# A change to a kernel

A Trainium2 kernel in raw Bass. Each change is traced through the code before it is run; then its result is given, and at the end why.

## The inputs

The reference program's inputs, by name, type and shape:

~~~text
x: float32 [2, 1024, 256]
ctx_1024: float32 [2, 154, 256]
g_xattn: float32 [4]
g_ffn: float32 [4]
L0_xattn_Wq: float32 [256, 256]
L0_xattn_Wk: float32 [256, 256]
L0_xattn_Wv: float32 [256, 256]
L0_xattn_gru_wih: float32 [768, 256]
L0_xattn_gru_whh: float32 [768, 256]
L0_xattn_gru_bih: float32 [768]
L0_xattn_gru_bhh: float32 [768]
L0_xattn_slot_norm_w: float32 [256]
L0_xattn_input_norm_w: float32 [256]
L0_ffn_packed_weight: int32 [16384]
L0_ffn_weight_scale: float32 [1]
L0_ffn_bias: float32 [256]
L1_xattn_wq: float32 [256, 256]
L1_xattn_bq: float32 [256]
L1_xattn_wk: float32 [256, 256]
L1_xattn_bk: float32 [256]
L1_xattn_wv: float32 [256, 256]
L1_xattn_bv: float32 [256]
L1_xattn_wo: float32 [256, 256]
L1_xattn_bo: float32 [256]
L1_ffn_weight: float32 [256, 256]
L1_ffn_aux_weight1: float32 [256, 256]
L1_ffn_aux_weight2: float32 [256, 256]
L1_ffn_bias: float32 [256]
L2_xattn_Wq: float32 [256, 256]
L2_xattn_bq: float32 [256]
L2_xattn_Wk: float32 [256, 256]
L2_xattn_bk: float32 [256]
L2_xattn_Wv: float32 [256, 256]
L2_xattn_bv: float32 [256]
L2_xattn_Wo: float32 [256, 256]
L2_xattn_bo: float32 [256]
L2_ffn_Wr: float32 [8, 256]
L2_ffn_br: float32 [8]
L2_ffn_W1: float32 [8, 1024, 256]
L2_ffn_b1: float32 [8, 1024]
L2_ffn_W2: float32 [8, 256, 1024]
L2_ffn_b2: float32 [8, 256]
L3_xattn_Wq: float32 [256, 256]
L3_xattn_bq: float32 [256]
L3_xattn_Wk: float32 [256, 256]
L3_xattn_bk: float32 [256]
L3_xattn_Wv: float32 [256, 256]
L3_xattn_bv: float32 [256]
L3_ffn_router_w: float32 [32, 256]
L3_ffn_router_bias: float32 [32]
L3_ffn_gate_w: float32 [32, 128, 256]
L3_ffn_up_w: float32 [32, 128, 256]
L3_ffn_down_w: float32 [32, 256, 128]
L3_ffn_sgate_w: float32 [512, 256]
L3_ffn_sup_w: float32 [512, 256]
L3_ffn_sdown_w: float32 [256, 512]
~~~

## The kernel

This version passes the check below. Parts that the changes do not touch are left out, as marked.

~~~python
import itertools
from contextlib import ExitStack
import concourse.bass as bass
from concourse import mybir
F32 = mybir.dt.float32
BF16 = mybir.dt.bfloat16
I32 = mybir.dt.int32
U32 = mybir.dt.uint32
ALU = mybir.AluOpType
ACT = mybir.ActivationFunctionType
AX = mybir.AxisListType
P = 128
B, S, D, M = 2, 1024, 256, 154
C = D // P
T = B * S // P
GT = 4
GN = GT * P
G = T // GT
# ... lines 19 to 22 left out
ITERS = 3
H, HD = 16, 16
# ... lines 25 to 30 stand in the diff
ROUND = 1.5 * 2 ** 23
LN_EPS, RMS_EPS = 1e-5, 1e-6
RSQRT_MAGIC = 0x5F3759DF
NEWTON = 3
class Chain:
    def __init__(self, eng, sem, per_turn=0, turn=0):
        self.eng, self.sem, self.n = eng, sem, 0
        self.base, self.per_turn = turn * per_turn, per_turn
    def step(self, ins):
        ins.then_inc(self.sem, 1)
        self.n += 1
    def settle(self, n=None):
        self.eng.wait_ge(self.sem, self.base + (self.n if n is None else n))
    def close(self):
        assert self.n == self.per_turn, (self.n, self.per_turn)
class Series:
    def __init__(self, sem, totals):
        self.sem, self.base, n = sem, {}, 0
# ... lines 49 to 51 left out
    def at(self, stage, n):
        return self.sem, self.base[stage] + n
class Alternate:
    def __init__(self, even, odd):
        self.series = even, odd
    def of(self, stage):
        return self.series[stage % 2].sem
    def at(self, stage, n):
        return self.series[stage % 2].at(stage, n)
def weight(ap):
    return ap.rearrange("(c p) n -> p c n", p=P)
def build(nc, d, out, last_stage):
    ctx = ExitStack()
    with ctx:
        def sb(name, shape, dt=F32):
            return ctx.enter_context(nc.sbuf_tensor(name, shape, dt))
        def sem(name):
            return ctx.enter_context(nc.semaphore(name))
        def series(name, totals):
            return Series(sem(name), totals)
        psum = ctx.enter_context(nc.psum_tensor("psum", [P, 8, 512], F32))
        bank = [psum[:, i] for i in range(8)]
        x_tok = sb("x_tok", [P, T, D])
        ident = sb("ident", [P, P])
        ones = sb("ones", [P, P])
        ctxT = sb("ctxT", [P, C, BM])
        tanh_g = sb("tanh_g", [P, 8])
        arena = sb("arena", [P, 32768])
        used = [0]
        def carve(cols, *shape, at=None):
            if at is None:
                at = used[0]
# ... lines 84 to 90 stand in the diff
        meanvar = sb("meanvar", [P, 2, GT, 2])
        add_row = sb("add_row", [P, 5, D])
        ident_bf = sb("ident_bf", [P, P], BF16)
        scrap = sb("scrap", [P, 64])
# ... lines 95 to 98 left out
        nwt = sb("nwt", [P, 2, 3, T])
# ... lines 100 to 162 left out
        shift_ln = sb("shift_ln", [P, G, GT])
# ... lines 164 to 192 left out
        probs6T = carve(2 * GN).rearrange("p (u n) -> p u n", u=2)
        probs6R = carve(2 * GN).rearrange("p (u n) -> p u n", u=2)
# ... lines 195 to 204 left out
        tanh_s = xq[:].rearrange("p u n -> p (u n)").bitcast(F32).rearrange("p (u n) -> p u n", u=2)
        xnT_more = arena[:, 28672:28672 + 1024].rearrange("p (c n) -> p c n", c=C)
# ... lines 207 to 214 stand in the diff
        qhidT = arena[:, 30720:31744].rearrange("p (u n) -> p u n", u=2)
        gathered7 = arena[:, 0:T * K4 * D].rearrange("p (t k d) -> p t k d", t=T, k=K4)
        before = sb("before", [P, P], BF16)
        upto = sb("upto", [P, 2, 32], BF16)
# ... lines 219 to 225 stand in the diff
            at = [0]
            def part(cols, dt=F32):
# ... lines 228 to 230 left out
            route[s_] = dict(
                E=E_, K=K_, NT=NT_,
                logits=part(T * E_).rearrange("p (t e) -> p t e", t=T),
                top=part(T * 8).rearrange("p (t k) -> p t k", k=8),
                index=part(T * 8, U32).rearrange("p (t k) -> p t k", k=8),
# ... lines 236 to 240 left out
                picked=part(T * E_).rearrange("p (t e) -> p t e", t=T),
                slot=part(T * K_).rearrange("p (t k) -> p t k", k=K_),
                slot_i=part(T * K_, I32).rearrange("p (t k) -> p t k", k=K_),
                start=part(2 * E_),
                share=part(T * K_).rearrange("p (t k) -> p t k", k=K_) if K_ > 1 else None,
                total=part(2 * T) if K_ > 1 else None,
                count=part(4),
                count_i=part(2, I32),
                tiles_b=part(P // 2, BF16),
                passed=part(NT_ // 2, BF16),
                expert=part(NT_, I32) if s_ == 7 else sb(f"expert{s_}", [1, NT_], I32)[:],
# ... lines 252 to 257 stand in the diff
                            ("query", 1, 1)))
            for k in range(16):
# ... lines 260 to 263 left out
            for n in range(SLOTS):
                yield from slot(n)
            n = SLOTS - 1
            yield from (("back", n, 0), ("back", n, 1), ("project", n, 0), ("project", n, 1))
        def slot(n):
# ... lines 269 to 279 left out
            def settle(*op):
                return [op] if settled is not None else []
# ... lines 282 to 331 left out
        ring, emptied_by = {}, []
# ... lines 333 to 350 left out
        xq_ready = sem("xq_ready")
# ... lines 352 to 369 left out
        zeroed = sem("zeroed")
# ... lines 371 to 374 left out
        ranks_done, count_done, tiles_ready, start_done, slots_ready, passed_ready, expert_done, expert_ready = (
            series(k, {s: 1 for s in (5, 7)}) for k in (
# ... lines 377 to 382 stand in the diff
        hpre_copied, h_act = sem("hpre_copied"), sem("h_act")
        gathered5_in = [sem(f"gathered5_in{g}") for g in range(G)]
        (shares_shifted, shares_exp, shared_hid, shared_done, shared_added, shared_down, shared_tanh, qtanh_ready,
         qgate_ready, qhid_ready, qhidT_ready, w7_loaded) = (
# ... lines 387 to 393 stand in the diff
        scored6, scores_read6, max_ready6, exp_ready6, turned6, main_copied6, rest_copied6, pv_done6 = (
            sem(k) for k in ("scored6", "scores_read6", "max_ready6", "exp_ready6", "turned6", "main_copied6",
# ... lines 396 to 426 left out
        gate_done = {k: sem(f"gate_{k}_done") for k in ("hn", "r", "z", "xn")}
        gate_read = {k: sem(f"gate_{k}_read") for k in ("hn", "r", "z", "xn")}
        cand_ready = sem("cand_ready")
        slotsT_ready = sem("slotsT_ready")
# ... lines 431 to 438 stand in the diff
            pool.memset(ones_bf[:], 1.0).then_inc(route_consts, 1)
            pool.iota(iota_e[:], [[1, 32]], base=0, channel_multiplier=0,
                      allow_small_or_imprecise_dtypes=True).then_inc(route_consts, 1)
            pool.iota(iota_n[:], [[1, 96]], base=0, channel_multiplier=0,
                      allow_small_or_imprecise_dtypes=True).then_inc(route_consts, 1)
            pool.wait_ge(route_consts, 2)
            pool.affine_select(before[:], ones_bf[:], [[1, P]], ALU.is_gt, 0.0, base=0,
                               channel_multiplier=-1).then_inc(route_consts, 1)
            pool.affine_select(upto[:, 0], ones_bf[:, 0:32], [[1, 32]], ALU.is_gt, 0.0, base=0,
                               channel_multiplier=-1).then_inc(route_consts, 1)
            pool.affine_select(upto[:, 1], ones_bf[:, 0:32], [[1, 32]], ALU.is_ge, 0.0, base=0,
                               channel_multiplier=-1).then_inc(route_consts, 1)
# ... lines 451 to 486 left out
        def route_scalar(act, s):
            for g in range(G):
                if g >= 2 and s == 5:
                    act.wait_ge(*logits_done.at(s, g - 1))
                elif g >= 2:
                    act.wait_ge(*x_done.at(6, G))
                copy_turned(act, s, g, place(s, g))
        def route_vector(dve, ch, s, br):
# ... lines 495 to 497 left out
            for g in range(G):
                ts_ = slice(g * GT, (g + 1) * GT)
                dve.wait_ge(*logits_done.at(s, g + 1))
                dve.tensor_tensor(r["logits"][:, ts_], bank[2 + g % 2][:, 0:GT * E].rearrange("p (t e) -> p t e", t=GT),
                                  br.unsqueeze(1).broadcast_to([P, GT, E]), ALU.add).then_inc(logits_read.sem, 1)
# ... lines 503 to 547 left out
                ch.step(dve.tensor_tensor(r["picked"], r["hot"][:, :, k], r["place"], ALU.mult))
                ch.settle()
                ch.step(dve.tensor_reduce(r["slot"][:, :, k], r["picked"], AX.X, ALU.add))
                ch.settle()
            dve.tensor_copy(r["slot_i"], r["slot"]).then_inc(slots_ready.sem, 1)
# ... lines 553 to 562 left out
            dve.tensor_copy(r["expert"][0:1, 0:names.shape[1]], names).then_inc(expert_ready.sem, 1)
        def scatter_gpsimd(pool, s, xs):
# ... lines 565 to 574 stand in the diff
            ch.step(dve.tensor_tensor(share, top, top[:, :, 0:1].broadcast_to([P, T, K4]), ALU.subtract))
            ch.settle()
            dve.tensor_copy(total[:, T:T + 1], gain(7)).then_inc(shares_shifted, 1)
            dve.wait_ge(shares_exp, 1)
            ch.step(dve.tensor_reduce(total[:, 0:T], share, AX.X, ALU.add))
            ch.settle()
            ch.step(dve.reciprocal(total[:, 0:T], total[:, 0:T]))
            ch.settle()
# ... lines 583 to 588 stand in the diff
                if k >= 2:
                    pe.wait_ge(shared_hid, k - 1)
                for j, w in enumerate((sgate, sup)):
# ... lines 592 to 613 left out
        def shared_scalar(act, groups):
            if groups[0] == 0:
                act.wait_ge(shares_shifted, 1)
                act.activation(route[7]["share"], route[7]["share"], ACT.Exp).then_inc(shares_exp, 1)
            for k in range(4 * groups[0], 4 * groups[-1] + 4):
                act.wait_ge(shared_done, k + 1)
                act.activation(tanh_s[:, k % 2], bank[2 * (k % 2)], ACT.Tanh, scale=0.5).then_inc(shared_tanh, 1)
        def shared_vector(dve, ch, groups):
            def add(g):
                for half in range(2):
                    dve.wait_ge(shared_down, 2 * g + half + 1)
                    t0 = g * GT + 2 * half
                    xs = x_tok[:, t0:t0 + 2].rearrange("p t d -> p (t d)")
                    dve.scalar_tensor_tensor(xs, bank[6 + half], gain(7), xs, ALU.mult, ALU.add).then_inc(shared_added, 1)
# ... lines 628 to 638 left out
            add(groups[-1])
        def quads_sync(sp):
# ... lines 641 to 666 stand in the diff
                word = pe.value_load(ex[0:1, bass.ds(q, 1)], min_val=0, max_val=E4 ** 4 - 1)
                return [(word >> (5 * t)) & (E4 - 1) for t in range(4)]
            def turn_in(u, turn):
                pe.wait_ge(*in_loaded[u].at(7, 16 * turn + 16))
                for c in range(C):
                    for t in range(4):
                        ins = pe.transpose(bank[c][:, t * P:(t + 1) * P], qin[:, u, t, c * P:(c + 1) * P], ident[:])
                    ins.then_inc(in_turned.sem, 1)
            def hidden(q, u, experts):
                pe.wait_ge(*inT_ready.at(7, 2 * q + 2))
                for t, e in enumerate(experts):
                    for c in range(C):
                        ins = pe.matmul(bank[2 + t // 2][:, (t % 2) * 2 * F4:(t % 2 + 1) * 2 * F4],
                                        qinT[:, u, c, t * P:(t + 1) * P],
# ... lines 681 to 688 left out
            def output(q, u, experts, first=False):
                if not first:
                    pe.wait_ge(*out_ready.at(7, q))
# ... lines 692 to 696 left out
            def step(q, u, turn, first=False):
                now, ahead = experts_of(q), experts_of(q + 1)
                hidden(q + 1, 1 - u, ahead)
                turn_in(u, turn)
                output(q, u, now, first)
                turn_hidden(q + 1, 1 - u)
# ... lines 703 to 718 left out
        def quads_scalar(act):
            def copy_in(q, u):
                for c in range(C):
                    act.wait_ge(*in_turned.at(7, 2 * q + c + 1))
                    act.activation(qinT[:, u, c], bank[c], ACT.Copy).then_inc(inT_ready.sem, 1)
            def tanh_gate(q, u):
                act.wait_ge(*hidden_done.at(7, q + 1))
                gate = psum[:, 2:4].rearrange("p b (t w n) -> p (b t) w n", t=2, w=2)[:, :, 0]
                act.activation(qtanh[:, u], gate, ACT.Tanh, scale=0.5).then_inc(qtanh_ready, 1)
# ... lines 728 to 734 left out
            with act.Fori(0, NQ // 2 - 1) as j:
# ... lines 736 to 739 left out
            tanh_gate(NQ - 1, 1)
            copy_hidden(NQ - 1, 1)
        def quads_vector(dve):
            up = psum[:, 2:4].rearrange("p b (t w n) -> p (b t) w n", t=2, w=2)[:, :, 1]
            gate = psum[:, 2:4].rearrange("p b (t w n) -> p (b t) w n", t=2, w=2)[:, :, 0]
            def hidden(q, u):
                dve.wait_ge(qtanh_ready, q + 1)
# ... lines 747 to 795 stand in the diff
            def store(i, u):
                sp.dma_start(ys5[bass.ds(i * P, P), :], yout[:, u]).then_inc(stored[u].sem, 16)
            sp.wait_ge(*scattered.at(5, T * 16))
            load(0, 0)
            load(1, 1)
            def step(q, u, first=False):
                sp.wait_ge(*in_turned.at(5, q + 1))
                load(q + 2, u)
                if not first:
                    sp.wait_ge(*out_ready.at(5, q))
                    store(q - 1, 1 - u)
            step(0, 0, first=True)
# ... lines 808 to 811 left out
            for q in range(NT2 - 3, NT2):
                sp.wait_ge(*out_ready.at(5, q + 1))
                store(q, q % 2)
        def expert_tiles_tensor(pe):
            ex = route[5]["expert"]
            def turn_in(u, turn):
                pe.wait_ge(*in_loaded[u].at(5, 16 * turn + 16))
# ... lines 819 to 848 left out
            def step(i, u, turn):
                now, ahead = expert_of(i), expert_of(i + 1)
                hidden(i + 1, 1 - u, ahead)
                turn_in(u, turn)
                output(i, u, now)
                turn_hidden(i + 1, 1 - u)
# ... lines 855 to 890 left out
        def expert_tiles_vector(dve):
            ex = route[5]["expert"]
            def copy_hidden(i, u):
                dve.wait_ge(*hidden_done.at(5, i + 1))
                dve.tensor_copy(hpre[:, u], psum[:, 2:4].rearrange("p b n -> p (b n)")).then_inc(hpre_copied, 1)
            def copy_out(i, u):
                e = dve.value_load(ex[0:1, bass.ds(i, 1)], min_val=0, max_val=E2 - 1)
                dve.wait_ge(*out_done.at(5, i + 1))
                dve.tensor_tensor(yout[:, u], bank[6 + u][:, 0:D], b2row[:, bass.ds(e * D, D)], ALU.add).then_inc(out_ready.sem, 1)
            dve.wait_ge(w5_loaded, 4 * 16)
            dve.wait_ge(*expert_ready.at(5, 1))
            dve.wait_ge(*scattered.at(5, T * 16))
            def steps(j):
                copy_hidden(2 * j + 1, 1)
                dve.wait_ge(*stored[0].at(5, 16 * j))
# ... lines 906 to 974 left out
        def single_context_vector(dve, ch):
            dve.wait_ge(w6_loaded, 4 * 16)
            for k in range(3):
                dve.tensor_reduce(max6[:, k:k + 1], w6[:, k].rearrange("p c n -> p (c n)"), AX.X, ALU.max,
                                  apply_absolute_value=True).then_inc(max_found, 1)
# ... lines 980 to 1065 left out
        def single_vector(dve, ch):
# ... lines 1067 to 1080 left out
            def finish(g):
# ... lines 1082 to 1095 left out
                for t in range(GT):
                    dve.wait_ge(pv_done6, 2 * g + t // 2 + 1)
                    xs = x_tok[:, g * GT + t]
                    ins = dve.scalar_tensor_tensor(xs, bank[6 + t // 2][:, (t % 2) * D:(t % 2 + 1) * D], col6[:, u, 3, t:t + 1],
                                                   xs, ALU.mult, ALU.add)
                    if t == GT - 1:
                        ins.then_inc(x_done.of(6), 1)
# ... lines 1103 to 1135 left out
        def layer_norm_parts(dve, ch, s, g):
# ... lines 1137 to 1142 left out
            for t in range(GT):
                ch.step(dve.bn_aggr(meanvar[:, u, t], stats[:, u, t]))
# ... lines 1145 to 1148 left out
            ch.step(dve.tensor_scalar(v, meanvar[:, u, :, 1], LN_EPS, None, ALU.add))
# ... lines 1150 to 1153 left out
            if s in (3, 4):
                dve.scalar_tensor_tensor(shift_ln[:, g], meanvar[:, u, :, 0], -1.0, y, ALU.mult, ALU.mult)
                dve.tensor_copy(scale_ln[:, g], y).then_inc(ln_ready[s], 1)
# ... lines 1157 to 1163 stand in the diff
                k = ch.n
                yield True
# ... lines 1166 to 1169 left out
        def run(parts, between=()):
# ... lines 1171 to 1189 left out
        def slot_iterations_gpsimd(pool):
            pool.wait_ge(*xnT_ready.at(0, G * C))
            pool.sem_inc(h_ready, 8)
            def squares(turn, q, first=False):
                pool.wait_ge(h_ready, turn * 8 + 2 * q + 2)
                if not first:
                    pool.wait_ge(ms_ready, turn * G + q - 1)
# ... lines 1197 to 1211 left out
        def mha_rows_gpsimd(pool, l):
# ... lines 1213 to 1217 left out
            pool.tensor_tensor(row, row, gain(2 + 2 * l).broadcast_to([P, D]), ALU.mult).then_inc(cvec_ready.sem, 1)
# ... lines 1219 to 1249 left out
        def add_row_gpsimd(pool, s, k, g):
            pool.wait_ge(*xn_ready.at(s, g + 1))
            xs = x_tok[:, g * GT:(g + 1) * GT]
            pool.tensor_tensor(xs, xs, add_row[:, k].unsqueeze(1).broadcast_to([P, GT, D]), ALU.add).then_inc(row_added.sem, 1)
# ... lines 1254 to 1452 left out
        def mha_tensor(pe):
# ... lines 1454 to 1459 left out
            def turn(n, c):
# ... lines 1461 to 1607 left out
        def slot_iterations_scalar(act):
            act.wait_ge(c_rms, 2)
            with act.Fori(0, ITERS) as it:
# ... lines 1611 to 1619 left out
                def gates(q, o):
                    j = 2 * q + o
                    for k, dst, bias, fn in (("hn", gate_u, 5, ACT.Identity), ("r", gate_r, 0, ACT.Tanh),
# ... lines 1623 to 1626 left out
                        act.activation(dst[:, o], bank[dict(hn=4, r=5, z=6)[k]][:], fn, bias=bsum[:, bias, o:o + 1],
                                       scale=0.5).then_inc(gate_read[k], 1)
                def candidate(q, o):
                    j = 2 * q + o
                    act.wait_ge(gate_read["xn"], it * 8 + j + 1)
                    act.activation(cand[:, o], cand[:, o], ACT.Tanh, bias=vec0[:, BIH + 2, o:o + 1]).then_inc(cand_ready, 1)
# ... lines 1633 to 1645 left out
        def ternary_scalar(act):
            for g in range(G):
                if g >= 2:
                    act.wait_ge(*project_ready.at(1, g - 1))
                for c in range(C):
                    act.wait_ge(*turned.at(1, g * C + c + 1))
                    act.activation(qT[:, g % 2, c, 0:GN], bank[c].bitcast(BF16)[:, 0:GN], ACT.Copy).then_inc(xnT_ready.sem, 1)
        def mha_constants_scalar(act):
            act.wait_ge(*x_done.at(0, G))
            act.wait_ge(masks_made, 2)
            act.wait_ge(consts_made, 1)
            act.activation(neg_bf.rearrange("p t (j q) -> p (t j) q", j=4)[:, :, 12:],
                           ones[:, 0:20].unsqueeze(1).broadcast_to([P, 4 * GT, 20]), ACT.Copy, scale=0.0).then_inc(ctx_made, 1)
            rests = ctxR.rearrange("p c b (q m) -> p (c b q) m", q=4)
            act.activation(rests[:, :, MR:], ones[:, 0:32 - MR].unsqueeze(1).broadcast_to([P, 4 * C * B, 32 - MR]), ACT.Copy,
                           scale=0.0)
# ... lines 1662 to 1683 left out
            act.activation(vals.rearrange("p l b r j n -> p (l b r j) n")[:, :, HD:],
                           ones[:, 0:HD].unsqueeze(1).broadcast_to([P, 32 * B, HD]), ACT.Copy).then_inc(ctx_made, 1)
            act.wait_ge(ctx_made, 4)
        def mha_context_scalar(act, l, part):
            k0, k1, v0, v1 = (bank[k] for k in ((2, 3, 4, 5) if l == 0 else (0, 1, 2, 3)))
            if part == 0:
                for o, src in enumerate((k0, k1)):
                    act.wait_ge(*context_done.at(l, o + 1))
                    for b in range(B):
                        for h in range(2):
                            ins = act.activation(keys[:, l, o, b, h, 0:M], src[:, b * M:(b + 1) * M], ACT.Identity,
                                                 bias=kbias[:, l, o, h:h + 1], scale=mask16[:, h:h + 1])
# ... lines 1696 to 1711 left out
        def mha_scalar(act):
# ... lines 1713 to 1715 left out
            def turn(n, c):
                src = filled(("turn", n, c))
                act.activation(xnT[:, 0, c], src, ACT.Copy).then_inc(ring_emptied["scalar"], 1)
            def query(n, o):
                src = filled(("query", n, o))
                act.activation(qhT[:, n % 3, o], src, ACT.Identity,
                               bias=vmha[:, n // G, 0, o:o + 1]).then_inc(ring_emptied["scalar"], 1)
            def shift(n):
                src = filled(("shift", n))
                act.activation(negT[:, n % 2], src.bitcast(BF16)[:, 0:GN], ACT.Copy).then_inc(ring_emptied["scalar"], 1)
            def weigh(n, r):
                act.wait_ge(weigh_done, weighed_at[n, r] + 1)
                act.activation(e_rest if r == 4 else e_head[:, r % 2], psum[:, 0:4], ACT.Exp,
                               scale=HD ** -0.5).then_inc(weighed, 1)
# ... lines 1730 to 1739 left out
                act.wait_ge(*emptied(("tri", g, 1)))
                act.activation(tri_out[:, g % 2], tri_out[:, g % 2], ACT.Tanh).then_inc(tri_tanh, 1)
# ... lines 1742 to 1748 stand in the diff
                if op[0] == "context":
                    mha_context_scalar(act, *op[1:])
                elif op[0] not in ("most", "untangle", "project", "tri", "settle", "rests"):
                    dict(turn=turn, query=query, shift=shift, weigh=weigh, values=values, back=back, tri_turn=tri_turn,
# ... lines 1753 to 1775 left out
        def slot_iterations_vector(dve):
            steps = sem("slot_steps")
            with dve.Fori(0, ITERS) as it:
                ch = Chain(dve, steps, SLOT_STEPS, it)
                def diagonal(q, col, j):
                    if j >= 2:
                        dve.wait_ge(spread_ready, it * 8 + j - 1)
                    dve.tensor_tensor(diag[:, q % 2].rearrange("p (t n) -> p t n", t=GT),
                                      ident[:].unsqueeze(1).broadcast_to([P, GT, P]),
                                      col.unsqueeze(2).broadcast_to([P, GT, P]), ALU.mult).then_inc(diag_ready, 1)
# ... lines 1786 to 1829 left out
                def argument(q, o):
# ... lines 1831 to 1834 left out
                    dve.wait_ge(gate_done["xn"], it * 8 + j + 1)
                    dve.tensor_tensor(cand[:, o], bank[7][:], gate_u[:, o], ALU.add).then_inc(gate_read["xn"], 1)
                def new_slots(q, o):
# ... lines 1838 to 1841 left out
                    dve.wait_ge(gate_done["xn"], it * 8 + 2 * q + 2)
# ... lines 1843 to 1876 left out
                dve.wait_ge(unpacked_ready, k + 1)
                dve.tensor_scalar(tern[:, :, k * 64:(k + 1) * 64], unpacked[:], -1.0, None, ALU.add).then_inc(tern_ready, 1)
# ... lines 1879 to 1885 stand in the diff
            ch.step(dve.tensor_scalar(top, top, 1e-5, None, ALU.max))
            k = ch.n
            yield
            ch.settle(k)
            ch.step(dve.reciprocal(scale, top))
# ... lines 1891 to 1893 left out
            ch.step(dve.tensor_scalar(scale, scale, 127.0, None, ALU.mult))
            ch.step(dve.tensor_scalar(back, top, wscale[:], 1.0 / 127.0, ALU.mult, ALU.mult))
            k = ch.n
            yield
# ... lines 1898 to 1915 stand in the diff
                for k in (2 * g, 2 * g + 1):
                    dve.wait_ge(slotsT_ready, k + 1)
                    xs = x_tok[:, 2 * k:2 * k + 2].rearrange("p t d -> p (t d)")
                    ins = dve.scalar_tensor_tensor(xs, bank[k], gain(0), xs, ALU.mult, ALU.add)
                    if k % 2:
                        ins.then_inc(x_done.of(0), 1)
# ... lines 1922 to 1929 left out
        def next_norm_parts(dve, ch, s, g):
            if s < last_stage:
                dve.wait_ge(*x_done.at(s, g + 1))
                yield from layer_norm_parts(dve, ch, s + 1, g)
        def ternary_vector(dve, ch):
            def finish(g):
                dve.wait_ge(*project_ready.at(1, g + 1))
                dve.wait_ge(*row_added.at(1, g + 1))
                for t in range(GT):
                    xs = x_tok[:, g * GT + t]
                    ins = dve.scalar_tensor_tensor(xs, bank[4 + 2 * (g % 2) + t // 2][:, (t % 2) * D:(t % 2 + 1) * D],
                                                   amax[:, g, 2, t:t + 1], xs, ALU.mult, ALU.add)
                    if t == GT - 1:
                        ins.then_inc(x_done.of(1), 1)
# ... lines 1944 to 1969 left out
        def mha_vector(dve, ch):
# ... lines 1971 to 1974 left out
            def most(n, k):
# ... lines 1976 to 1979 left out
                dve.tensor_reduce(neg[:, n % 2, t, 2 * pair:2 * pair + 2, 2 * c:2 * c + 2],
                                  psum[:, 4:6, 0:2 * M].rearrange("p b (h m) -> p b h m", h=2),
                                  AX.X, ALU.max, negate=True).then_inc(most_found, 1)
# ... lines 1983 to 1989 left out
            def project(n, half):
# ... lines 1991 to 1996 left out
                xs = x_tok[:, t0:t0 + 2].rearrange("p t d -> p (t d)")
                dve.scalar_tensor_tensor(xs, src, gain(s), xs, ALU.mult, ALU.add).then_inc(ring_emptied["vector"], 1)
                if half == 1:
                    dve.wait_ge(*emptied(("project", n, 1)))
                    dve.sem_inc(x_done.of(s), 1)
# ... lines 2002 to 2007 left out
            def settle(g):
                dve.wait_ge(tri_tanh, g + 1)
                xs = x_tok[:, g * GT:(g + 1) * GT].rearrange("p t d -> p (t d)")
                dve.scalar_tensor_tensor(xs, tri_out[:, g % 2], gain(3), xs, ALU.mult, ALU.add).then_inc(x_done.of(3), 1)
                norms[4] = next_norm_parts(dve, ch, 3, g)
# ... lines 2013 to 2033 left out
        def _(sp):
            sp.dma_start(x_tok[:], d["x"].rearrange("(t p) d -> p t d", p=P)).then_inc(x_loaded, 16)
            sp.dma_start(ctxT[:], d["ctxT"].rearrange("(c p) n -> p c n", p=P)).then_inc(ctx_loaded, 16)
            sp.dma_start(tanh_g[:], d["gains"].partition_broadcast(P)).then_inc(gains_loaded, 16)
            for k, name in enumerate(("wq0", "wk0", "wv0")):
# ... lines 2039 to 2044 left out
            for k, name in enumerate(("row1", "row2", "row4", "row6", "row3")):
                sp.dma_start(add_row[:, k], d[name].partition_broadcast(P)).then_inc(rows_loaded, 16)
            for k, name in enumerate(("tri_wT", "tri_a1T", "tri_a2")):
                sp.dma_start(wtri[:, k], weight(d[name])).then_inc(w3_loaded, 16)
# ... lines 2049 to 2057 stand in the diff
                    for k, name in enumerate(("wq", "wk", "wv", "wo")):
                        sp.dma_start(wmha[:, l, k], weight(d[f"{name}{l + 1}"])).then_inc(wmha_loaded[l], 16)
                    sp.dma_start(vmha[:, l], d[f"vec{l + 1}"].rearrange("p (v c) -> p v c", c=C)).then_inc(wmha_loaded[l], 16)
            if last_stage >= 5:
                sp.wait_ge(*x_done.at(3, G))
# ... lines 2063 to 2066 left out
                sp.wait_ge(*x_done.at(4, G))
# ... lines 2068 to 2071 left out
            if last_stage >= 6:
                sp.wait_ge(*out_done.at(5, NT2))
# ... lines 2074 to 2076 left out
            if last_stage >= 7:
                sp.wait_ge(*x_done.at(5, G))
# ... lines 2079 to 2089 left out
            for g in range(G):
                sp.wait_ge(*x_done.at(last_stage, g + 1))
                sp.dma_start(out.rearrange("(t p) d -> p t d", p=P)[:, g * GT:(g + 1) * GT],
                             x_tok[:, g * GT:(g + 1) * GT]).then_inc(out_stored, 16)
            sp.wait_ge(out_stored, G * 16)
        @block.gpsimd
        def _(pool):
            pool.iota(pidx[:, 0:1], [[0, 1]], base=0, channel_multiplier=1).then_inc(masks_made, 1)
            pool.memset(ones[:], 1.0).then_inc(consts_made, 1)
            pool.wait_ge(consts_made, 1)
            pool.affine_select(ident[:], ones[:], [[-1, P]], ALU.is_equal, 0.0, base=0,
                               channel_multiplier=1).then_inc(consts_made, 1)
# ... lines 2102 to 2110 left out
            pool.tensor_tensor(row, row, gain(1).broadcast_to([P, D]), ALU.mult).then_inc(rows_ready, 1)
            row = add_row[:, 3]
            pool.tensor_tensor(row, row, gain(6).broadcast_to([P, D]), ALU.mult).then_inc(rows_ready, 1)
# ... lines 2114 to 2121 left out
                scatter_gpsimd(pool, 5, xs5)
                gather_gpsimd(pool)
# ... lines 2124 to 2131 stand in the diff
            start_slots_tensor(pe)
            context_slots_tensor(pe)
# ... lines 2134 to 2143 left out
            if last_stage >= 5:
                route_tensor(pe, 5, wr5, (w5_loaded, 4 * 16), free=lambda: pe.wait_ge(*x_done.at(4, G)))
# ... lines 2146 to 2149 left out
            if last_stage >= 7:
                route_tensor(pe, 7, wr7, (ws_loaded, 5 * 16), free=lambda: pe.wait_ge(*x_done.at(6, G)))
                shared_tensor(pe, range(G - 1))
                quads_tensor(pe)
                pe.wait_ge(*out_ready.at(7, NQ))
# ... lines 2155 to 2261 left out
~~~

## The check

Each version is built for the chip and then run in the instruction-level simulator with its race detector on. The run must end, and the outputs must be finite and agree with the reference within bounds. A version can fail by a data race, a semaphore race, a deadlock, NaN or inf, wrong values, a read of memory that it has not written, or a refusal by the build. The simulator fills memory that was never written with NaN and refuses most reads of bytes that still belong to an earlier tile.

## Change 1, to the kernel above

~~~diff
--- before.py
+++ after.py
@@ -25,6 +25,8 @@
 E4, K4, F4 = 32, 4, 128
 NT4 = K4 * T + E4
 NQ = NT4 // 4
+EX = 12
+DX = D + EX
 FS = K4 * F4
 E2, F2 = 8, 1024
 NT2 = T + E2
@@ -84,7 +86,7 @@
                 used[0] += cols
             assert at + cols <= 32768
             return arena[:, at:at + cols]
-        xn = sb("xn", [P, G, GT, D])
+        xn = sb("xn", [P, G, GT, DX])
         xq = sb("xq", [P, 2, GT * D], BF16)
         xnT = sb("xnT", [P, 2, C, GN])
         stats = sb("stats", [P, 2, GT, 6])
@@ -207,8 +209,8 @@
         xnT_last = side[:, 3200:3200 + 1024].rearrange("p (c n) -> p c n", c=C)
         hshared = arena[:, 30720:30720 + 2048].rearrange("p (h n) -> p h n", n=GN)
         xn_flat = xn[:].rearrange("p g t d -> p (g t d)")
-        qin = xn_flat[:, 0:2048].rearrange("p (u t d) -> p u t d", u=2, t=4)
-        qinT = xn_flat[:, 2048:4096].rearrange("p (u c n) -> p u c n", u=2, c=C)
+        qin = xn_flat[:, 0:8 * DX].rearrange("p (u t d) -> p u t d", u=2, t=4)
+        qinT = xn_flat[:, 8 * DX:8 * DX + 2048].rearrange("p (u c n) -> p u c n", u=2, c=C)
         qout = xnT[:].rearrange("p u c n -> p (u c n)").rearrange("p (u n) -> p u n", u=2)
         qtanh = arena[:, 28672:29696].rearrange("p (u t n) -> p u t n", u=2, t=4)
         qhid = arena[:, 29696:30720].rearrange("p (u t n) -> p u t n", u=2, t=4)
@@ -219,7 +221,7 @@
         ones_bf = sb("ones_bf", [P, P], BF16)
         iota_e = sb("iota_e", [P, 32])
         iota_n = sb("iota_n", [P, 96])
-        zeros = sb("zeros", [P, D])
+        zeros = sb("zeros", [P, DX])
         route = {}
         for s_, E_, K_, NT_, region in ((5, E2, 1, NT2, xq[:].rearrange("p u n -> p (u n)").bitcast(F32)),
                                       (7, E4, K4, NT4, arena[:, TAIL:28672])):
@@ -252,6 +254,15 @@
                 expert_f=part(NT_) if s_ == 7 else sb(f"expert_f{s_}", [1, NT_])[:])
             assert at[0] <= region.shape[1], at[0]
         SLOTS = 2 * G
+        r7 = route[7]
+        rowid = r7["logits"].rearrange("p t e -> p (t e)")[:, 0:NT4]
+        spare = r7["picked"].rearrange("p t e -> p (t e)")
+        mine = spare[:, 0:32].rearrange("p (u t k) -> p u t k", u=2, t=4)
+        chosen = spare[:, 32:96].rearrange("p (u t w k) -> p u t w k", u=2, t=4, w=2)
+        weight_row = spare[:, 96:112].rearrange("p (u t w) -> p u t w", u=2, t=4)
+        unused_row = spare[:, 128:128 + NT4]
+        no_token = spare[:, 120:128].rearrange("p (u t) -> p u t", u=2)
+        row_i = spare[:, 112:120].bitcast(I32).rearrange("p (u t) -> p u t", u=2)
         def flow():
             yield from (("turn", 0, 0), ("turn", 0, 1), ("query", 0, 0), ("query", 0, 1))
             between = iter((("context", 1, 0), ("turn", 1, 0), ("turn", 1, 1), ("context", 1, 1), ("query", 1, 0),
@@ -377,6 +388,8 @@
                 "ranks_done", "count_done", "tiles_ready", "start_done", "slots_ready", "passed_ready", "expert_done", "expert_ready"))
         scattered = series("scattered", {5: 16 * T, 7: 16 * T * 4})
         in_loaded, stored = ([series(f"{k}{u}", {5: 8 * NT2, 7: 8 * NQ}) for u in range(2)] for k in ("in_loaded", "stored"))
+        selected, chosen_ready, extras_ready, rowid_made = (
+            sem(k) for k in ("selected", "chosen_ready", "extras_ready", "rowid_made"))
         in_turned, inT_ready = (series(k, {5: NT2, 7: 2 * NQ}) for k in ("in_turned", "inT_ready"))
         hidden_done, out_done, out_ready = (series(k, {5: NT2, 7: NQ}) for k in ("hidden_done", "out_done", "out_ready"))
         hidden_turned = series("hidden_turned", {5: 2 * NT2, 7: NQ})
@@ -387,7 +400,8 @@
             sem(k) for k in ("shares_shifted", "shares_exp", "shared_hid", "shared_done", "shared_added", "shared_down",
                              "shared_tanh", "qtanh_ready", "qgate_ready", "qhid_ready", "qhidT_ready", "w7_loaded"))
         ws_loaded = sem("ws_loaded")
-        gathered7_in = [sem(f"gathered7_in{i}") for i in range(G + 1)]
+        gathered7_in = [sem(f"gathered7_in{i}") for i in range(G)]
+        sent7 = [sem(f"sent7_{u}") for u in range(2)]
         w6_loaded, max_found, max_turned, max_diag, max_spread, w6_rounded, kp_done, kp_ready, ctx6_done, ctx6_ready = (
             sem(k) for k in ("w6_loaded", "max_found", "max_turned", "max_diag", "max_spread", "w6_rounded", "kp_done",
                              "kp_ready", "ctx6_done", "ctx6_ready"))
@@ -431,8 +445,8 @@
         x_done = Alternate(series("x_done_even", {s: G for s in (0, 2, 4, 6)}), series("x_done_odd", {s: G for s in (1, 3, 5, 7)}))
         xs5 = nc.dram_tensor("xs5", (NT2 * P, D), F32, kind="Internal").ap()
         ys5 = nc.dram_tensor("ys5", (NT2 * P, D), F32, kind="Internal").ap()
-        xs7 = nc.dram_tensor("xs7", (NT4 * P, D), F32, kind="Internal").ap()
-        ys7 = nc.dram_tensor("ys7", (NT4 * P, D), F32, kind="Internal").ap()
+        xs7 = nc.dram_tensor("xs7", (NT4 * P, DX), F32, kind="Internal").ap()
+        ys7 = nc.dram_tensor("ys7", (1 + T * P * K4 + NT4 * P, D), F32, kind="Internal").ap()
         block = ctx.enter_context(nc.Block())
         def route_constants_gpsimd(pool):
             pool.memset(zeros[:], 0.0).then_inc(route_consts, 1)
@@ -565,10 +579,12 @@
             r = route[s]
             pool.wait_ge(*slots_ready.at(s, 1))
             pool.wait_ge(zeroed, 2 * 16)
+            if s == 7:
+                pool.wait_ge(extras_ready, 2)
             for n in range(T):
                 for k in range(r["K"]):
                     pool.indirect_dma_start(xs, bass.IndirectOffsetOnAxis(r["slot_i"][:, n, k:k + 1].bitcast(U32), 0),
-                                            xn[:, n // GT, n % GT], None).then_inc(scattered.sem, 16)
+                                            xn[:, n // GT, n % GT, 0:xs.shape[1]], None).then_inc(scattered.sem, 16)
         def shares_vector(dve, ch):
             r = route[7]
             top, share, total = r["top"][:, :, 0:K4], r["share"], r["total"]
@@ -583,6 +599,10 @@
             ch.step(dve.tensor_scalar(total[:, 0:T], total[:, 0:T], gain(7), None, ALU.mult))
             ch.settle()
             ch.step(dve.tensor_tensor(share, share, total[:, 0:T].unsqueeze(2).broadcast_to([P, T, K4]), ALU.mult))
+            ch.settle()
+            extras = xn[:].rearrange("p g t d -> p (g t) d")[:, :, D:]
+            ch.step(dve.tensor_copy(extras[:, :, 0:K4], r["slot"]))
+            dve.tensor_copy(extras[:, :, K4:2 * K4], share).then_inc(extras_ready, 1)
         def shared_tensor(pe, groups):
             def hidden(k):
                 g, h = k // 4, k % 4
@@ -641,26 +661,22 @@
             def load(q, u):
                 sp.dma_start(qin[:, u], xs7[bass.ds(q * 4 * P, 4 * P), :].rearrange("(t p) d -> p t d", p=P)
                              ).then_inc(in_loaded[u].sem, 16)
-            def store(q, u):
-                sp.dma_start(ys7[bass.ds(q * 4 * P, 4 * P), :].rearrange("(t p) d -> p t d", p=P),
-                             qout[:, u].rearrange("p (t d) -> p t d", d=D)).then_inc(stored[u].sem, 16)
             sp.wait_ge(*scattered.at(7, T * K4 * 16))
             load(0, 0)
             load(1, 1)
-            def step(q, u, first=False):
+            def step(q, u):
                 sp.wait_ge(*in_turned.at(7, 2 * (q + 1)))
+                sp.wait_ge(selected, q + 1)
                 load(q + 2, u)
-                if not first:
-                    sp.wait_ge(*out_ready.at(7, q))
-                    store(q - 1, 1 - u)
-            step(0, 0, first=True)
-            step(1, 1)
-            with sp.Fori(1, NQ // 2 - 1) as j:
+            with sp.Fori(0, NQ // 2 - 1) as j:
                 step(2 * j, 0)
                 step(2 * j + 1, 1)
-            for q in range(NQ - 3, NQ):
-                sp.wait_ge(*out_ready.at(7, q + 1))
-                store(q, q % 2)
+            for u in range(2):
+                sp.wait_ge(sent7[u], NQ // 2 * 64)
+            for g in range(G):
+                sp.dma_start(gathered7[:, g * GT:(g + 1) * GT],
+                             ys7[1 + g * GN * K4:1 + (g + 1) * GN * K4].rearrange("(t p k) d -> p t k d", p=P, k=K4)
+                             ).then_inc(gathered7_in[g], 16)
         def quads_tensor(pe):
             ex = route[7]["expert"]
             def experts_of(q):
@@ -747,49 +763,71 @@
                 dve.scalar_tensor_tensor(qtanh[:, u], qtanh[:, u], 1.0, gate, ALU.add, ALU.mult).then_inc(qgate_ready, 1)
                 dve.wait_ge(qgate_ready, q + 1)
                 dve.scalar_tensor_tensor(qhid[:, u], qtanh[:, u], 0.5, up, ALU.mult, ALU.mult).then_inc(qhid_ready, 1)
+            def select(q, u, turn):
+                dve.wait_ge(*in_loaded[u].at(7, 16 * turn + 16))
+                extras = qin[:, u, :, D:]
+                four = slice(4 * q, 4 * q + 4) if isinstance(q, int) else bass.ds(q * 4, 4)
+                dve.tensor_tensor(mine[:, u], extras[:, :, 0:K4], rowid[:, four].unsqueeze(2).broadcast_to([P, 4, K4]), ALU.is_equal).then_inc(chosen_ready, 1)
+                dve.wait_ge(chosen_ready, 4 * q + 1)
+                dve.tensor_tensor(chosen[:, u], extras[:, :, K4:].rearrange("p t (w k) -> p t w k", w=2),
+                                  mine[:, u].unsqueeze(2).broadcast_to([P, 4, 2, K4]), ALU.mult).then_inc(chosen_ready, 1)
+                dve.wait_ge(chosen_ready, 4 * q + 2)
+                dve.tensor_reduce(weight_row[:, u], chosen[:, u], AX.X, ALU.add).then_inc(chosen_ready, 1)
+                dve.wait_ge(chosen_ready, 4 * q + 3)
+                dve.scalar_tensor_tensor(no_token[:, u], weight_row[:, u, :, 1], 0.0, unused_row[:, four], ALU.is_equal,
+                                         ALU.mult).then_inc(chosen_ready, 1)
+                dve.wait_ge(chosen_ready, 4 * q + 4)
+                dve.sem_inc(selected, 1)
             def copy_out(q, u):
+                dve.wait_ge(selected, q + 1)
+                dve.tensor_tensor(row_i[:, u], no_token[:, u], weight_row[:, u, :, 1], ALU.add)
                 dve.wait_ge(*out_done.at(7, q + 1))
-                dve.tensor_copy(qout[:, u], psum[:, 6:8].rearrange("p b n -> p (b n)")).then_inc(out_ready.sem, 1)
+                for t in range(4):
+                    ins = dve.tensor_scalar(qout[:, u, t * D:(t + 1) * D], bank[6 + t // 2][:, (t % 2) * D:(t % 2 + 1) * D],
+                                            weight_row[:, u, t, 0:1], None, ALU.mult)
+                ins.then_inc(out_ready.sem, 1)
+            dve.wait_ge(rowid_made, 2)
             hidden(0, 0)
+            select(0, 0, 0)
             hidden(1, 1)
+            select(1, 1, 0)
             copy_out(0, 0)
+            select(2, 0, 1)
             hidden(2, 0)
             copy_out(1, 1)
+            select(3, 1, 1)
             with dve.Fori(1, NQ // 2 - 1) as j:
                 hidden(2 * j + 1, 1)
-                dve.wait_ge(*stored[0].at(7, 16 * j))
+                dve.wait_ge(sent7[0], 64 * j)
                 copy_out(2 * j, 0)
+                select(2 * j + 2, 0, j + 1)
                 hidden(2 * j + 2, 0)
-                dve.wait_ge(*stored[1].at(7, 16 * j))
+                dve.wait_ge(sent7[1], 64 * j)
                 copy_out(2 * j + 1, 1)
+                select(2 * j + 3, 1, j + 1)
             hidden(NQ - 1, 1)
             for u in range(2):
-                dve.wait_ge(*stored[u].at(7, 16 * (NQ // 2 - 1)))
+                dve.wait_ge(sent7[u], 64 * (NQ // 2 - 1))
                 copy_out(NQ - 2 + u, u)
-        combined7 = [range(g * GT, (g + 1) * GT) for g in range(G - 1)]
-        combined7 += [range(T - GT, T - GT // 2), range(T - GT // 2, T)]
-        def gather7_gpsimd(pool):
-            for u in range(2):
-                pool.wait_ge(*stored[u].at(7, NQ // 2 * 16))
-            for i, tiles in enumerate(combined7):
-                for n in tiles:
-                    for k in range(K4):
-                        pool.indirect_dma_start(gathered7[:, n, k], None, ys7, bass.IndirectOffsetOnAxis(
-                            route[7]["slot_i"][:, n, k:k + 1].bitcast(U32), 0)).then_inc(gathered7_in[i], 16)
+        def scatter_out_gpsimd(pool):
+            for q in range(NQ):
+                u = q % 2
+                pool.wait_ge(*out_ready.at(7, q + 1))
+                for t in range(4):
+                    pool.indirect_dma_start(ys7, bass.IndirectOffsetOnAxis(row_i[:, u, t:t + 1].bitcast(U32), 0),
+                                            qout[:, u, t * D:(t + 1) * D], None).then_inc(sent7[u], 16)
         def combine7_vector(dve, ch):
             dve.wait_ge(shared_added, 2 * G)
             ch.settle()
-            for i, tiles in enumerate(combined7):
-                dve.wait_ge(gathered7_in[i], 16 * len(tiles) * K4)
+            for g in range(G):
+                dve.wait_ge(gathered7_in[g], 16)
+                xs = x_tok[:, g * GT:(g + 1) * GT]
                 for k in range(K4):
-                    for n in tiles:
-                        ins = dve.scalar_tensor_tensor(x_tok[:, n], gathered7[:, n, k], route[7]["share"][:, n, k:k + 1],
-                                                       x_tok[:, n], ALU.mult, ALU.add)
-                        if k < K4 - 1:
-                            ch.step(ins)
-                    ch.settle()
-                if tiles[-1] % GT == GT - 1:
-                    ins.then_inc(x_done.of(7), 1)
+                    ins = dve.tensor_tensor(xs, xs, gathered7[:, g * GT:(g + 1) * GT, k], ALU.add)
+                    if k < K4 - 1:
+                        ch.step(ins)
+                        ch.settle()
+                ins.then_inc(x_done.of(7), 1)
         def expert_tiles_sync(sp):
             def load(i, u):
                 sp.dma_start(xin[:, u], xs5[bass.ds(i * P, P), :]).then_inc(in_loaded[u].sem, 16)
@@ -1157,7 +1195,7 @@
                 yield
                 return
             for t in range(GT):
-                ins = dve.tensor_scalar(xn[:, g, t], x_tok[:, g * GT + t], meanvar[:, u, t, 0:1],
+                ins = dve.tensor_scalar(xn[:, g, t, 0:D], x_tok[:, g * GT + t], meanvar[:, u, t, 0:1],
                                         nwt[:, u, 1, t:t + 1], ALU.subtract, ALU.mult)
                 if t == GT - 1:
                     ins.then_inc(xn_ready.of(s), 1)
@@ -1742,7 +1780,7 @@
             def normalise(s, g):
                 act.wait_ge(ln_ready[s], g + 1)
                 for t in range(GT):
-                    ins = act.activation(xn[:, g, t], x_tok[:, g * GT + t], ACT.Identity, bias=shift_ln[:, g, t:t + 1],
+                    ins = act.activation(xn[:, g, t, 0:D], x_tok[:, g * GT + t], ACT.Identity, bias=shift_ln[:, g, t:t + 1],
                                          scale=scale_ln[:, g, t:t + 1])
                 ins.then_inc(xn_ready.of(s), 1)
             for op in flow():
@@ -1879,7 +1917,7 @@
         def quantise(dve, ch, g):
             top, scale, back = (amax[:, g, k] for k in range(3))
             dve.wait_ge(*xn_ready.at(1, g + 1))
-            ch.step(dve.tensor_reduce(top, xn[:, g], AX.X, ALU.max, apply_absolute_value=True))
+            ch.step(dve.tensor_reduce(top, xn[:, g, :, 0:D], AX.X, ALU.max, apply_absolute_value=True))
             k = ch.n
             yield
             ch.settle(k)
@@ -1898,18 +1936,18 @@
             ch.settle(k)
             ch.step(dve.tensor_scalar(back, back, gain(1), None, ALU.mult))
             for t in range(GT):
-                ch.step(dve.tensor_scalar(xn[:, g, t], xn[:, g, t], scale[:, t:t + 1], ROUND, ALU.mult, ALU.add))
+                ch.step(dve.tensor_scalar(xn[:, g, t, 0:D], xn[:, g, t, 0:D], scale[:, t:t + 1], ROUND, ALU.mult, ALU.add))
             k = ch.n
             yield
             ch.settle(k)
-            flat = xn[:, g].rearrange("p t d -> p (t d)")
+            flat = xn[:, g, :, 0:D]
             ch.step(dve.tensor_scalar(flat, flat, -ROUND, 127.0, ALU.add, ALU.min))
             k = ch.n
             yield
             ch.settle(k)
             if g >= 2:
                 dve.wait_ge(*turned.at(1, (g - 1) * C))
-            dve.tensor_scalar(xq[:, g % 2], flat, -128.0, None, ALU.max).then_inc(xq_ready, 1)
+            dve.tensor_scalar(xq[:, g % 2].rearrange("p (t d) -> p t d", d=D), flat, -128.0, None, ALU.max).then_inc(xq_ready, 1)
         def finish_slots_vector(dve, ch):
             dve.wait_ge(gains_ready, 1)
             def finish(g):
@@ -2049,9 +2087,9 @@
             if last_stage >= 5:
                 sp.wait_ge(route_consts, 1)
                 sp.dma_start(xs5.rearrange("(t p) d -> p t d", p=P),
-                             zeros[:].unsqueeze(1).broadcast_to([P, NT2, D])).then_inc(zeroed, 16)
+                             zeros[:, 0:D].unsqueeze(1).broadcast_to([P, NT2, D])).then_inc(zeroed, 16)
                 sp.dma_start(xs7.rearrange("(t p) d -> p t d", p=P),
-                             zeros[:].unsqueeze(1).broadcast_to([P, NT4, D])).then_inc(zeroed, 16)
+                             zeros[:].unsqueeze(1).broadcast_to([P, NT4, DX])).then_inc(zeroed, 16)
             if last_stage >= 2:
                 sp.wait_ge(*x_done.at(0, G))
                 for l in range(2):
@@ -2124,8 +2162,14 @@
             if last_stage >= 6:
                 add_rows_gpsimd(pool, 6, 3)
             if last_stage >= 7:
+                pool.iota(xn[:].rearrange("p g t d -> p (g t) d")[:, :, D + 2 * K4:], [[K4 * P, T], [1, K4]], base=1,
+                          channel_multiplier=K4, allow_small_or_imprecise_dtypes=True).then_inc(extras_ready, 1)
                 scatter_gpsimd(pool, 7, xs7)
-                gather7_gpsimd(pool)
+                pool.iota(rowid, [[P, NT4]], base=0, channel_multiplier=1,
+                          allow_small_or_imprecise_dtypes=True).then_inc(rowid_made, 1)
+                pool.iota(unused_row, [[P, NT4]], base=1 + T * P * K4, channel_multiplier=1,
+                          allow_small_or_imprecise_dtypes=True).then_inc(rowid_made, 1)
+                scatter_out_gpsimd(pool)
         @block.tensor
         def _(pe):
             pe.wait_ge(consts_made, 2)
~~~

### Trace

1. The hunks, in order.
   - Constants: `EX = 12`, `DX = 268`. With T=16, G=4, GT=4, K4=4: NT4=96, NQ=24.
   - `xn` becomes [P,4,4,268]. `qin` and `qinT` are re-cut from `xn_flat`, and `zeros` widens to 268.
   - New views over `route[7]`'s `logits` (`rowid`) and `picked` (`mine`, `chosen`, `weight_row`, `row_i`, `no_token`, `unused_row`).
   - New semaphores `selected`, `chosen_ready`, `extras_ready`, `rowid_made`, `sent7[2]`; `gathered7_in` goes from 5 to 4.
   - `xs7` rows grow to 268 columns; `ys7` becomes 1+8192+12288 = 20481 rows.
   - `scatter_gpsimd` waits on `extras_ready` and slices the source; `shares_vector` writes extras.
   - `quads_sync` drops the stores and adds four plain gathers.
   - `quads_vector` gains `select`, and `copy_out` scales; `gather7_gpsimd` becomes `scatter_out_gpsimd`; `combine7_vector` only adds.
   - Normalise, `normalise` and `quantise` slice `0:D`; the zero fill is re-sliced; the Pool block gains three iotas.

2. Geometry. `xn_flat` has 16*268 = 4288 columns. `qin` is 0:2144, exactly tiles 0 to 7, and `qinT` is 2144:4192, inside 4288. Loads into `qin` follow `sp.wait_ge(*scattered.at(7, T * K4 * 16))`, so every scatter has read `xn`. `qinT` is written after `in_turned`, which follows a load.

3. Views. `picked` and `logits` are 512 columns each. `mine` is 2*4*4=32 (0:32), `chosen` 64 (32:96), `weight_row` 16 (96:112), `row_i` 112:120, `no_token` 120:128, `unused_row` 128:224. They are disjoint. Can Pool's iotas over `logits` and `picked` hit a late DVE read? Pool issues them after `scatter_gpsimd`, which waits for `extras_ready` 2. One of those increments is on a DVE instruction after all the `slot` arithmetic, so DVE's routing uses are behind it. The left-out lines 553 to 562 may read these views, but they precede `shares_vector` if routing is called first, which `shares_vector`'s use of `r["top"]` and `r["slot"]` requires.

4. Extras. Iota: 1 + 512*t + 4*p + k into columns 264:268. Slots go to 256:260 and shares to 260:264. All twelve columns are written. The slot copy carries only the chain increment; does `extras_ready` on the next copy cover it? The Trainium skill's PSUM page calls the VectorE queue strict FIFO with engine-attached increments firing on completion, and `copy_out` and normalise rest on the same last-instruction increment. The multiplied `share` is settled before being copied. `extras_ready` has two increments in all and the wait asks for both, so no partial count can pass.

5. Does the new wait make a cycle? Pool's scatter needs `shares_vector`, which needs `shares_exp` from ACT, which needs only `shares_shifted`. DVE must reach `shares_vector` before the quads, since `shared_scalar` starts with `act.wait_ge(shares_shifted, 1)` and PE's `shared_tensor` precedes `quads_tensor`. No cycle.

6. `select` by hand, q=0: `rowid[:, 0:4]` is 128*n+p, the row numbering of `load`. A token with four distinct slots matches exactly one k; `mine` picks its share and its row id. The id is at least 1, so `no_token` is 0. An empty row has all-zero extras from the zero fill. Row 0, if empty, matches 0 four times, but shares and ids are 0, so the sum stays 0 and `no_token` is `unused_row`. Those ids run from 8193 to 20480, below 20481, and are unique. Every value is below 2^24, so fp32 is exact. No index repeats within a scatter.

7. Waits in `select`: `chosen_ready` counts 4q+1 to 4q+4, each awaited before the next dependent read; `sem_inc(selected, 1)` comes after 4q+4. `copy_out` waits `selected` q+1 before reading `no_token` and `weight_row`, the pointer scalar included. That answers the skill's warning about stale reads on one engine. `chosen` uses three free dimensions, the limit of the three 3-D patterns named for the tensor-tensor layout. All SBUF inputs start at partition 0, and each scaling takes one PSUM tensor.

8. DVE order: select 0, 1, 2, 3, then j=1..10 gives 2j+2 and 2j+3, that is 4 to 23. Turns: select(2,0,1); j=10 gives turn 11 for q=22 and 23. `copy_out` covers 0, 1, 2..21 and 22, 23. Complete.

9. SP: j=0..10 gives steps 0..21 and loads 2..23. `load(q+2,u)` waits for `in_turned` 2(q+1) and `selected` q+1, so PE and DVE have finished with the slot. Middle trip j=5: `select(12)` waits for load 12, released by `select(10)` (issued at j=4) and PE's turn of tile 10. PE's step(10) turns tile 12 before output(10); DVE reaches `copy_out(10)` with `select(10)` already done. No cycle. Each `in_loaded[u]` has at most one load in flight.

10. `row_i` and `qout` reuse. `copy_out(2j)` follows `dve.wait_ge(sent7[0], 64 * j)`. Scatters 0, 2, .., 2j-2 give j*4*16 = 64j, and Pool cannot issue the scatter for 2j before `out_ready` 2j+1. The wait therefore needs every outstanding increment, and index and data reads are complete. The last wait is 64*11; SP's is 12*64=768. The `row_i` write lies before the scaling whose last instruction raises `out_ready`, and Pool waits for that. PE's reuse of banks 6 and 7 still sits behind `out_ready`.

11. Removed waits. `stored[u].at(7, ..)` has no remaining printed waiter; stage 5's increments and bases are unchanged. SP's gathers follow both `sent7` totals, which imply every `copy_out`, hence every `out_done`; arena 0:16384 is free of the quad matmuls. Rows 1+(128t+p)*4+k match the iota, and rows 1..8192 are all written because each token holds four slots.

12. Combine: each g waits 16 on its own semaphore, then four adds with settles between them; the last raises `x_done`. `xs` is shaped [P,4,256], as is `gathered7[..., k]`. The first add comes after `shared_added` 2G.

13. Slicing of `xn`: the printed normalisers and `quantise` address 0:D; the `xq` view of 1024 columns is [4,256]. The stage-5 scatter slices by `xs.shape[1]` = 256. Could an omitted line still flatten `xn[:, g]` to 1024 columns or read uninitialised extras? Those lines are left out, so this is not decided.

14. Resources: `xn` grows 768 bytes and `zeros` 48 per partition; five more semaphores net. Totals cannot be formed. The xs7 zero fill gives 8*96 = 768 rows per engine, far below the 65,535 limit.

15. Weighing: no printed fault was found. The riskiest new access is the rewrite of `row_i` and `qout` under Pool's scatter, closed by `dve.wait_ge(sent7[0], 64 * j)` and its twin. What remains is an unseen alias of `xn` or a builder limit. The forecast is a pass.

Verdict before the run: it passes the check (chance of passing: 80 in 100).

### Result

The version passed the check. It also gave the right result on a Trainium2 chip.

## Why change 1 passed

A near version failed with a data race:

~~~text
RaceCondition: Single-core race (core 0)
WRITE(ys7) without proper synchronization with prior op WRITE(ys7) that updates sent7_0 to 64, but this WRITE only waited on sent7_0 >= 0. Both are SDMA packets (numbered per (queue, engine) ring, over the whole run, in the order their producers registered them): prior is packets on SWDGE queue 0 (qPoolDynamic) engines 0,1,2,3,4,5,6,7,8,9,10,11,12,13,14,15 (#99 on engine 0); current is packets on SWDGE queue 0 (qPoolDynamic) engines 0,1,2,3,4,5,6,7,8,9,10,11,12,13,14,15 (#102 on engine 0): the two DMAs spray these bytes over their engines differently (or the simulator does not know which engin [cut]
[cut]
~~~

From that version to this one:

~~~diff
--- before.py
+++ after.py
@@ -261,4 +261,6 @@
         chosen = spare[:, 32:96].rearrange("p (u t w k) -> p u t w k", u=2, t=4, w=2)
         weight_row = spare[:, 96:112].rearrange("p (u t w) -> p u t w", u=2, t=4)
+        unused_row = spare[:, 128:128 + NT4]
+        no_token = spare[:, 120:128].rearrange("p (u t) -> p u t", u=2)
         row_i = spare[:, 112:120].bitcast(I32).rearrange("p (u t) -> p u t", u=2)
         def flow():
@@ -445,5 +447,5 @@
         ys5 = nc.dram_tensor("ys5", (NT2 * P, D), F32, kind="Internal").ap()
         xs7 = nc.dram_tensor("xs7", (NT4 * P, DX), F32, kind="Internal").ap()
-        ys7 = nc.dram_tensor("ys7", (1 + T * P * K4, D), F32, kind="Internal").ap()
+        ys7 = nc.dram_tensor("ys7", (1 + T * P * K4 + NT4 * P, D), F32, kind="Internal").ap()
         block = ctx.enter_context(nc.Block())
         def route_constants_gpsimd(pool):
@@ -765,15 +767,19 @@
                 dve.wait_ge(*in_loaded[u].at(7, 16 * turn + 16))
                 extras = qin[:, u, :, D:]
-                dve.tensor_tensor(mine[:, u], extras[:, :, 0:K4],
-                                  (rowid[:, bass.ds(q * 4, 4)] if not isinstance(q, int) else rowid[:, 4 * q:4 * q + 4]
-                                   ).unsqueeze(2).broadcast_to([P, 4, K4]), ALU.is_equal).then_inc(chosen_ready, 1)
-                dve.wait_ge(chosen_ready, 2 * q + 1)
+                four = slice(4 * q, 4 * q + 4) if isinstance(q, int) else bass.ds(q * 4, 4)
+                dve.tensor_tensor(mine[:, u], extras[:, :, 0:K4], rowid[:, four].unsqueeze(2).broadcast_to([P, 4, K4]), ALU.is_equal).then_inc(chosen_ready, 1)
+                dve.wait_ge(chosen_ready, 4 * q + 1)
                 dve.tensor_tensor(chosen[:, u], extras[:, :, K4:].rearrange("p t (w k) -> p t w k", w=2),
                                   mine[:, u].unsqueeze(2).broadcast_to([P, 4, 2, K4]), ALU.mult).then_inc(chosen_ready, 1)
-                dve.wait_ge(chosen_ready, 2 * q + 2)
-                dve.tensor_reduce(weight_row[:, u], chosen[:, u], AX.X, ALU.add).then_inc(selected, 1)
+                dve.wait_ge(chosen_ready, 4 * q + 2)
+                dve.tensor_reduce(weight_row[:, u], chosen[:, u], AX.X, ALU.add).then_inc(chosen_ready, 1)
+                dve.wait_ge(chosen_ready, 4 * q + 3)
+                dve.scalar_tensor_tensor(no_token[:, u], weight_row[:, u, :, 1], 0.0, unused_row[:, four], ALU.is_equal,
+                                         ALU.mult).then_inc(chosen_ready, 1)
+                dve.wait_ge(chosen_ready, 4 * q + 4)
+                dve.sem_inc(selected, 1)
             def copy_out(q, u):
                 dve.wait_ge(selected, q + 1)
-                dve.tensor_copy(row_i[:, u], weight_row[:, u, :, 1])
+                dve.tensor_tensor(row_i[:, u], no_token[:, u], weight_row[:, u, :, 1], ALU.add)
                 dve.wait_ge(*out_done.at(7, q + 1))
                 for t in range(4):
@@ -781,5 +787,5 @@
                                             weight_row[:, u, t, 0:1], None, ALU.mult)
                 ins.then_inc(out_ready.sem, 1)
-            dve.wait_ge(rowid_made, 1)
+            dve.wait_ge(rowid_made, 2)
             hidden(0, 0)
             select(0, 0, 0)
@@ -2162,4 +2168,6 @@
                 pool.iota(rowid, [[P, NT4]], base=0, channel_multiplier=1,
                           allow_small_or_imprecise_dtypes=True).then_inc(rowid_made, 1)
+                pool.iota(unused_row, [[P, NT4]], base=1 + T * P * K4, channel_multiplier=1,
+                          allow_small_or_imprecise_dtypes=True).then_inc(rowid_made, 1)
                 scatter_out_gpsimd(pool)
         @block.tensor
~~~

The place most likely to break is the output scatter into `ys7`: 24 × 4 indirect DMAs, issued by Pool with no wait of its own on an earlier scatter's `sent7`; only the waits before `copy_out` order a scatter, behind those of two quads earlier. That is sound only if no two of them that can be in flight together write the same row.

In the near version an empty slot's id stayed 0, because its extras are the zero fill, and `row_i` was a plain copy of it. Every empty slot therefore wrote row 0 of `ys7`, within one DMA and across DMAs. The message reports exactly this: a `WRITE(ys7)` against a prior `WRITE(ys7)`, the current one having "only waited on sent7_0 >= 0". The printed part names no row; only row 0 can be shared, since real ids are distinct.

Here `no_token` multiplies "id equals 0" by `unused_row`, and `row_i` is the sum. Empty slots get 8193 + 128n + p, so 8193 to 20480, one row each, inside the 20481 rows that `ys7` now has. Real ids cover 1 to 8192.

The deciding rule is in the message, and the DMA page agrees: the writes of two DMAs on one queue are not ordered, and destination indices must be unique within one DMA. All empty slots in the near version would have written zeros, to a row that the final loads skip; no chip run of it is shown.

The trace in hindsight. Step 6 decided it: empty ids run "from 8193 to 20480, below 20481, and are unique", which recounts correctly. It concluded only "No index repeats within a scatter", although distinct ids also separate different scatters, and that is the pair the message reports.

Step 14 counts "five more semaphores net". Four are named in the new group, `sent7` adds two and `gathered7_in` loses one, so the net is five; that count stands.

Step 3 leans on left-out lines 553 to 562 and on the call order; step 13 leaves unseen uses of `xn` open. The pass settles both for the simulator, and the correct result on the chip supports them there. Step 15 called reuse of `row_i` riskiest; uniqueness of rows was riskier.

To carry over. When a change scatters rows by computed index through several indirect DMAs with no wait between them, work out the index that padding or empty entries get, and check that it is distinct both within each DMA and across all that can be in flight.
